# A change to a kernel

A Trainium2 kernel in raw Bass. Each change is traced through the code before it is run; then its result is given, and at the end why.

## The inputs

The reference program's inputs, by name, type and shape:

~~~text
x: float32 [2, 1024, 256]
ctx_768: float32 [2, 64, 192]
mask_BxS2_bk0: bool [2, 64]
L0_xattn_ln_x_g: float32 [192]
L0_xattn_ln_x_b: float32 [192]
L0_xattn_ln_l_g: float32 [256]
L0_xattn_ln_l_b: float32 [256]
L0_xattn_qn_g: float32 [64]
L0_xattn_kn_g: float32 [64]
L0_xattn_Wq: float32 [256, 256]
L0_xattn_Wkv: float32 [512, 192]
L0_xattn_Wlkv: float32 [512, 256]
L0_xattn_Wo: float32 [256, 256]
L0_xattn_bo: float32 [256]
L0_ffn_gate_w: float32 [8, 256]
L0_ffn_expert_gate: float32 [8, 704, 256]
L0_ffn_expert_up: float32 [8, 704, 256]
L0_ffn_expert_down: float32 [8, 256, 704]
L0_ffn_shared_gate: float32 [704, 256]
L0_ffn_shared_up: float32 [704, 256]
L0_ffn_shared_down: float32 [256, 704]
L1_xattn_Wq: float32 [256, 256]
L1_xattn_Wk: float32 [256, 192]
L1_xattn_Wv: float32 [256, 192]
L1_xattn_Wo: float32 [256, 256]
L1_xattn_bo: float32 [256]
L1_ffn_Wg: float32 [256, 8]
L1_ffn_W1: float32 [8, 256, 1024]
L1_ffn_b1: float32 [8, 1024]
L1_ffn_W2: float32 [8, 1024, 256]
L1_ffn_b2: float32 [8, 256]
~~~

## The kernel

This version passes the check below. Parts that the changes do not touch are left out, as marked.

~~~python
from contextlib import ExitStack
import numpy as np
import concourse.bass as bass
from concourse import mybir
ALU = mybir.AluOpType
ACT = mybir.ActivationFunctionType
AX = mybir.AxisListType
F32 = mybir.dt.float32
F32R = mybir.dt.float32r
BF16 = mybir.dt.bfloat16
I32 = mybir.dt.int32
U32 = mybir.dt.uint32
U8 = mybir.dt.uint8
ds = bass.ds
P = 128
B = 2
S = 1024
T = B * S
TILES = T // P
GT = 4
GROUPS = TILES // GT
GPB = GROUPS // B
D = 256
KC = D // P
C = 64
DC = 192
KX = 2
PX = DC // KX
H = 4
HD = 64
KT = S // P + 1
KEYS = KT * P
CTX0 = S
PIECE = KEYS // 3
BIG = 1.0e30
LN_EPS = 1e-5
RMS_EPS = 1e-8
RT_SHIFTED, RT_PICKED, RT_PADDED = 2, 17, 58
R1_GATES, R1_FLAGS, R1_CHOSEN = 2, 8, 25
UNITS = H * GT
E = 8
F = 704
FA = 384
FB = F - FA
FT = 6
FW = 2 * KC * F + FT * D
SHARED = TILES
LEAST = 2
ROUTED = 2 * T // P + LEAST * E
CHOSEN = T * 2 // E
CT = CHOSEN // P
# ... lines 52 to 55 left out
CUTS = 4
CUT = FW1 // CUTS
BITS = 30
ROUNDS = BITS // 2
XG = D + E
COUNT_FROM_ONE = "tx yst ys1 srch ev_d ev_a ring0 ring1 lgc h_s ye x1a y1e yb1 shf".split()
def ring_uses():
    uses, before, bank = {}, [0, 0], 0
    def use(key, b):
        uses[key] = b, before[b]
        before[b] += 1
        return 1 - b
# ... lines 68 to 80 left out
USES, RING = ring_uses()
def build(nc, ap, out):
    ctx = ExitStack()
    with ctx:
        def sb(name, shape, dt=F32, scope=ctx):
            return scope.enter_context(nc.sbuf_tensor(name, shape, dt))
        def sem(name):
            return ctx.enter_context(nc.semaphore(name))
        psum = ctx.enter_context(nc.psum_tensor("psum", [P, 8, 512], F32))
# ... lines 90 to 92 left out
        ident_r = sb("ident_r", [P, P], F32R)
        neg_half = sb("neg_half", [P, 4 * H * GT * 2])
        zeros = sb("zeros", [P, D])
        stat = sb("stat", [P, TILES, 6])
# ... lines 97 to 107 left out
        wo_l = sb("wo_l", [P, H, D], F32R, att)
        qk_gain = sb("qk_gain", [P, 2 * D], F32, att)
        bo = sb("bo", [P, D], F32, att)
        ln_g = sb("ln_g", [P, KC], F32, att)
# ... lines 112 to 118 left out
        lnl = sb("lnl", [P, GT, KC, P], F32R, prj)
        qkv = sb("qkv", [P, GT, 3 * D], F32, prj)
        sq = sb("sq", [P, 2, 2 * D], F32, prj)
        ssq = sb("ssq", [P, GT, 2 * H], F32, prj)
        rms = sb("rms", [P, GT, 2 * H], F32, prj)
        parts = sb("parts", [P, 2, 3 * H, P], F32R, prj)
        prj.close()
        raw = ExitStack()
        wqkv = sb("wqkv", [P, KC, 3 * D], F32, raw)
        wkvx = sb("wkvx", [PX, KX, 2 * D], F32, raw)
        wkvx_h = sb("wkvx_h", [PX, KX, 2 * D], F32R, raw)
        wkvx_l = sb("wkvx_l", [PX, KX, 2 * D], F32R, raw)
        wo = sb("wo", [P, H, D], F32, raw)
        xc = sb("xc", [P, DC], F32, raw)
        xcn = sb("xcn", [P, DC], F32, raw)
        cf = sb("cf", [PX, KX, P], F32, raw)
        ch = sb("ch", [PX, KX, P], F32R, raw)
        cl = sb("cl", [PX, KX, P], F32R, raw)
        lnx_g = sb("lnx_g", [PX, KX], F32, raw)
        lnx_b = sb("lnx_b", [PX, KX], F32, raw)
        ckv = sb("ckv", [P, 2 * D], F32, raw)
        csq = sb("csq", [P, D], F32, raw)
        cstat = sb("cstat", [P, 6], F32, raw)
        cmv = sb("cmv", [P, 2], F32, raw)
        crs = sb("crs", [P, 1], F32, raw)
        cms = sb("cms", [P, H], F32, raw)
        cparts = sb("cparts", [P, 2 * H, P], F32R, raw)
        mask_u8 = sb("mask_u8", [1, B * C], U8, raw)
        mask_f = sb("mask_f", [1, B * C], F32, raw)
        raw.close()
        act_ = ExitStack()
        qs = sb("qs", [P, H, GT * P], F32R, act_)
# ... lines 151 to 192 left out
        before = sb("before", [P, P], F32, moe)
# ... lines 194 to 279 left out
        rows1 = nc.dram_tensor("token_rows", [T, XG], F32, kind="Internal").ap()
        rows = nc.dram_tensor("expert_rows", [(ROUTED + TILES) * P, D], F32, kind="Internal").ap()
        results = nc.dram_tensor("expert_results", [(ROUTED + TILES) * P, D], F32, kind="Internal").ap()
        names = """x_in consts w_in ident0 ident1 identr cst stat_s aggr_s veps rstd_s xn_s xt_s tp lnf_s
            lnh_s lnl_s qkv_s raw_s sq_s ss_s rms0 rms_s nrm_s ng_s hi_s lo_s vh_s vl_s t12 ev_a
            ev_d wsp_h wsp_l mask_s c_dve c_act c_pool c_pe qs_s sc_s mx_s exp_s rc_s pt_s ph_s
            ring0 ring1 ol_s sr_s o_s oh_s y_s xb_s ones_s zero_s zeroed gw_in xs0_s tp0 xnT_s lg_s
            lgc rt rt_e rt_pe tbl scat wr_in ws_h ws_l tx xbi xh_s xl_s gu si_s h_s th hh_s hl_s yo
            ye yst got0 got1 out0 a1_in a1_h a1_l zk c1_pe c1_act c1_dve vsc xs1_s tp1 x1h x1l q1
            q1h q1l sc1 mx1 sb1 e1 sm1 rc1 pn1 pt1 p1h p1l o1 o1h o1l y1 x1a x1b v_in vs_hs vs_ls
            b_in k1c r1 r1_e srch cmpd cnt met own hots hot_pe found_s cnd shf best cns eno row1 ga0
            ga1 xe_t xe_hs xe_ls h1 gl_s gh_s gls gval_s y1e yb1 ys1 sadd""".split()
        s = {n: sem(n) for n in names}
# ... lines 293 to 295 left out
        def projected(engine, b):
            engine.wait_ge(s["vl_s"], (b + 1) * (GPB * GT))
            engine.wait_ge(s["ev_a"], 1 + (b + 1) * (GPB * 6))
            engine.wait_ge(s["ev_d"], 1 + (b + 1) * (GPB * 6))
        def attention_done(engine):
            for bank in range(2):
                engine.wait_ge(s[f"ring{bank}"], 1 + GROUPS * RING[bank])
        @block.sync
        def _(sp):
            for name in COUNT_FROM_ONE:
                sp.sem_inc(s[name], 1)
            for g in range(GROUPS):
                sp.dma_start(x[:, g * GT:(g + 1) * GT, :], x_tiled[:, g * GT:(g + 1) * GT, :]).then_inc(s["x_in"], 16)
# ... lines 309 to 312 left out
            sp.dma_start(ln_b[:], ap["ln_b"]).then_inc(s["consts"], 16)
            sp.dma_start(qk_gain[:], ap["qk_gain"].partition_broadcast(P)).then_inc(s["consts"], 16)
            sp.dma_start(bo[:], ap["bo0"].partition_broadcast(P)).then_inc(s["consts"], 16)
            sp.dma_start(mask_u8[:], ap["mask"]).then_inc(s["consts"], 16)
# ... lines 317 to 329 left out
            def load_block(m):
                sp.wait_ge(s["tx"], 1 + m + SHARED)
                sp.dma_start(xb[:], rows[ds(m * P, P), :]).then_inc(s["xbi"], 16)
# ... lines 333 to 355 left out
            sp.wait_ge(s["row1"], 32)
            with sp.Fori(1, E) as w:
                sp.wait_ge(s["vs_ls"], w * CUTS)
                sp.dma_start(v_raw[:], ap["experts1"][ds(w, 1)].rearrange("o p c -> p (o c)")).then_inc(s["v_in"], 16)
        @block.gpsimd
        def _(pool):
            pool.memset(zeros[:], 0.0).then_inc(s["zero_s"], 1)
            pool.memset(ident[:], 0.0).then_inc(s["ident0"], 1)
            pool.memset(neg_half[:], -0.5).then_inc(s["cst"], 1)
            pool.wait_ge(s["ident0"], 1)
            pool.affine_select(out=ident[:], in_=ident[:], compare_op=ALU.not_equal, fill=1.0, base=0,
                               pattern=[[-1, P]], channel_multiplier=1).then_inc(s["ident1"], 1)
            pool.memset(mask_rows[:], 0.0).then_inc(s["cst"], 1)
            pool.memset(first_row[:], 0.0).then_inc(s["cst"], 1)
            pool.wait_ge(s["cst"], 3)
            pool.memset(mask_rows[0:1, :, PIECE - P:], -BIG).then_inc(s["cst"], 1)
            pool.memset(first_row[0:1], 1.0).then_inc(s["cst"], 1)
            pool.wait_ge(s["consts"], 8 * 16)
            pool.tensor_scalar(qk_gain[:, 0:D], qk_gain[:, 0:D], HD ** -0.5, None, ALU.mult).then_inc(s["cst"], 1)
            pool.wait_ge(s["cst"], 6)
            pool.wait_ge(s["c_dve"], 2)
            pool.tensor_scalar(crs[:], cmv[:, 1:2], LN_EPS, None, ALU.add).then_inc(s["c_pool"], 1)
            pool.wait_ge(s["c_pool"], 1)
            pool.tensor_tensor(crs[:], crs[:], neg_half[:, 0:1], ALU.pow).then_inc(s["c_pool"], 1)
            def inverse_std(n):
                pool.wait_ge(s["aggr_s"], TILES * (n + 1))
                pool.tensor_scalar(rstd[:], mean_var[:, :, 1], LN_EPS, None, ALU.add).then_inc(s["veps"], 1)
                pool.wait_ge(s["veps"], n + 1)
                pool.tensor_tensor(rstd[:], rstd[:], neg_half[:, 0:TILES], ALU.pow).then_inc(s["rstd_s"], 1)
            pool.wait_ge(s["wsp_h"], 3)
            pool.tensor_tensor(wkvx_l[:], wkvx[:], wkvx_h[:].bitcast(F32), ALU.subtract).then_inc(s["wsp_l"], 1)
            pool.tensor_tensor(wqkv_l[:], wqkv[:], wqkv_h[:].bitcast(F32), ALU.subtract).then_inc(s["wsp_l"], 1)
            pool.tensor_tensor(wo_l[:], wo[:], wo_h[:].bitcast(F32), ALU.subtract).then_inc(s["wsp_l"], 1)
            pool.wait_ge(s["c_dve"], 6)
            pool.tensor_scalar(cms[:], cms[:], 1.0 / HD, RMS_EPS ** 2, ALU.mult, ALU.max).then_inc(s["c_pool"], 1)
            pool.wait_ge(s["c_pool"], 3)
            pool.tensor_tensor(cms[:], cms[:], neg_half[:, 0:H], ALU.pow).then_inc(s["c_pool"], 1)
            for n in range(2):
                inverse_std(n)
            pool.wait_ge(s["xn_s"], TILES)
            for t in range(TILES):
                pool.tensor_tensor(x[:, t, :], x[:, t, :], bo[:], ALU.add).then_inc(s["xb_s"], 1)
            with pool.Fori(0, B) as b:
                with pool.Fori(0, GPB) as gg:
                    g = b * GPB + gg
                    for t in range(GT):
                        pool.wait_ge(s["lnh_s"], g * GT + t + 1)
                        pool.tensor_tensor(lnl[:, t], lnf[:, t], lnh[:, t].bitcast(F32), ALU.subtract).then_inc(s["lnl_s"], 1)
                    pool.wait_ge(s["ss_s"], (g + 1) * GT)
                    pool.sem_inc(s["met"], 1)
                    pool.tensor_scalar(rms[:], ssq[:], 1.0 / HD, RMS_EPS ** 2, ALU.mult, ALU.max).then_inc(s["rms0"], 1)
                    pool.wait_ge(s["rms0"], g + 1)
                    pool.tensor_tensor(rms[:], rms[:], neg_half[:, 0:2 * H * GT].rearrange("p (t h) -> p t h", t=GT),
                                       ALU.pow).then_inc(s["rms_s"], 1)
                    for t in range(GT):
                        pool.wait_ge(s["nrm_s"], g * GT + t + 1)
                        pool.tensor_tensor(qkv[:, t, 0:2 * D], qkv[:, t, 0:2 * D], qk_gain[:], ALU.mult).then_inc(s["ng_s"], 1)
                        pool.wait_ge(s["vh_s"], g * GT + t + 1)
                        vt = v[:, ds(gg * GT + t, 1), :, :]
                        pool.tensor_tensor(vt[:, 0, :, HD:P], qkv[:, t, 2 * D:].rearrange("p (h d) -> p h d", h=H),
                                           vt[:, 0, :, 0:HD].bitcast(F32), ALU.subtract).then_inc(s["vl_s"], 1)
                with pool.Fori(0, GPB) as gg:
                    g = b * GPB + gg
                    for h in range(H):
                        pool.wait_ge(s["oh_s"], g * H + h + 1)
                        pool.tensor_tensor(oT_l[:, h, :], oT[:], oT_h[:, h, :].bitcast(F32), ALU.subtract).then_inc(s["ol_s"], 1)
            attention_done(pool)
            pool.memset(ones[:], 1.0).then_inc(s["ones_s"], 1)
            pool.memset(before[:], 1.0).then_inc(s["ones_s"], 1)
            pool.iota(favour[:], pattern=[[0, TILES], [-1, E]], base=E, channel_multiplier=0,
                      allow_small_or_imprecise_dtypes=True).then_inc(s["ones_s"], 1)
            pool.wait_ge(s["ones_s"], 3)
            pool.affine_select(out=before[:], in_=before[:], compare_op=ALU.is_ge, fill=0.0, base=-1,
                               pattern=[[1, P]], channel_multiplier=-1).then_inc(s["ones_s"], 1)
            inverse_std(2)
            def load_weights(w):
                pool.dma_start(w_raw[:], ap["experts0"][ds(w, 1)].rearrange("o p c -> p (o c)")).then_inc(s["wr_in"], 16)
            def split_weights(w, side):
                pool.wait_ge(s["wr_in"], 16 * (w + 1))
                pool.sem_inc(s["met"], 1)
                pool.tensor_copy(w_h[side][:], w_raw[:]).then_inc(s["ws_h"], 1)
                pool.wait_ge(s["ws_h"], w + 1)
                pool.tensor_tensor(w_l[side][:], w_raw[:], w_h[side][:].bitcast(F32), ALU.subtract).then_inc(s["ws_l"], 1)
                pool.wait_ge(s["ws_l"], w + 1)
# ... lines 440 to 451 left out
            with pool.Fori(0, (E - 2) // 2) as p:
                for side in range(2):
                    w = p * 2 + 2 + side
                    done = pool.value_load(table[0:1, 0, ds(w - 1, 1)], min_val=0, max_val=ROUTED)
                    pool.wait_ge(s["yo"], done + SHARED)
                    pool.sem_inc(s["met"], 1)
                    split_weights(w, side)
                    load_weights(w + 1)
            done = pool.value_load(table[0:1, 0, E - 1:E], min_val=0, max_val=ROUTED)
            pool.wait_ge(s["yo"], done + SHARED)
            pool.sem_inc(s["met"], 1)
            split_weights(E, 0)
            total = pool.value_load(table[0:1, 0, E + 1:E + 2], min_val=1, max_val=ROUTED)
            pool.wait_ge(s["yst"], 1 + total * 16)
            pool.sem_inc(s["met"], 1)
            for t in range(TILES):
                for k in range(2):
# ... lines 469 to 503 left out
            def gather(e, side):
                pool.tensor_copy(own[side][:], tokens[:, ds(e, 1), :].rearrange("p o t -> p (o t)")).then_inc(s["own"], 1)
                pool.wait_ge(s["own"], e + 1)
                pool.sem_inc(s["met"], 1)
                for t in range(CT):
                    pool.indirect_dma_start(
                        out=gathered[side][:, t, :], out_offset=None, in_=rows1,
                        in_offset=bass.IndirectOffsetOnAxis(ap=own[side][:, t:t + 1], axis=0),
                        bounds_check=T - 1, oob_is_err=False).then_inc(s[f"ga{side}"], 16)
# ... lines 513 to 515 left out
            def expert(e, side, last):
                pool.wait_ge(s["sadd"], 16 + e * (CT * 16))
                if not last:
                    pool.wait_ge(s["ys1"], 1 + e * CT)
                    pool.sem_inc(s["met"], 1)
                    gather(e + 1, 1 - side)
                pool.wait_ge(s["ys1"], 1 + (e + 1) * CT)
                pool.sem_inc(s["met"], 1)
                for t in range(CT):
                    pool.indirect_dma_start(
# ... lines 526 to 535 left out
        def _(act):
            def copy(o, i, name, n=1):
                act.activation(o, i, ACT.Copy).then_inc(s[name], n)
# ... lines 539 to 542 left out
            copy(wqkv_h[:], wqkv[:], "wsp_h")
            copy(wo_h[:], wo[:], "wsp_h")
            act.wait_ge(s["c_dve"], 5)
            copy(ch[:], cf[:], "c_act")
            act.wait_ge(s["c_pe"], 2)
            copy(ckv[:], psum[:, 1, :], "c_act")
            act.wait_ge(s["c_act"], 2)
            act.activation(csq[:], ckv[:, 0:D], ACT.Square).then_inc(s["c_act"], 1)
            copy(v[:, KT - 1, :, 0:HD], ckv[:, D:].rearrange("p (h d) -> p h d", h=H), "c_act")
            act.wait_ge(s["c_dve"], 9)
            khead = ckv[:, 0:D].rearrange("p (h d) -> p h d", h=H).unsqueeze(2).broadcast_to((P, H, 2, HD))
            copy(cparts[:, 0:H, :].rearrange("p h (r d) -> p h r d", r=2), khead, "c_act")
            act.wait_ge(s["c_pe"], 4)
            copy(kT[:, :, 0, CTX0:], psum[:, 2, :].rearrange("p (h k) -> p h k", h=H), "c_act")
            with act.Fori(0, B) as b:
                with act.Fori(0, GPB) as gg:
                    g = b * GPB + gg
                    for t in range(GT):
                        act.wait_ge(s["lnf_s"], (g * GT + t + 1) * KC)
                        copy(lnh[:, t], lnf[:, t], "lnh_s")
                    for t in range(GT):
                        act.wait_ge(s["qkv_s"], g * GT + t + 1)
                        copy(qkv[:, t, :], psum[:, 2 * (t % 2):2 * (t % 2) + 2, :].rearrange("p b c -> p (b c)")[:, 0:3 * D],
                             "raw_s")
                        act.wait_ge(s["raw_s"], g * GT + t + 1)
                        if t >= 2:
                            act.wait_ge(s["ss_s"], g * GT + t - 1)
                        act.activation(sq[:, t % 2, :], qkv[:, t, 0:2 * D], ACT.Square).then_inc(s["sq_s"], 1)
                        vt = v[:, ds(gg * GT + t, 1), :, 0:HD]
                        copy(vt[:, 0], qkv[:, t, 2 * D:].rearrange("p (h d) -> p h d", h=H), "vh_s")
                    def high_parts(t):
                        act.wait_ge(s["ng_s"], g * GT + t + 1)
                        if t >= 2:
                            act.wait_ge(s["t12"], g * 12 + 3 * (t - 1))
                        copy(parts[:, t % 2, 0:H, 0:HD], qkv[:, t, 0:D].rearrange("p (h d) -> p h d", h=H), "hi_s")
                        kk = qkv[:, t, D:2 * D].rearrange("p (h d) -> p h d", h=H).unsqueeze(2).broadcast_to((P, H, 2, HD))
                        copy(parts[:, t % 2, H:2 * H, :].rearrange("p h (r d) -> p h r d", r=2), kk, "hi_s")
                    def evacuate(t):
                        for c in range(3):
                            if (3 * t + c) % 2 == 0:
                                act.wait_ge(s["t12"], g * 12 + 3 * t + c + 1)
                                src = psum[:, 6, :].rearrange("p (h k) -> p h k", h=H)
                                cols = ds(gg * (GT * P) + t * P, P)
                                dst = qT[:, :, cols] if c == 0 else kT[:, :, c - 1, cols]
                                copy(dst, src, "ev_a")
                    high_parts(0)
                    for t in range(GT):
                        if t + 1 < GT:
                            high_parts(t + 1)
                        evacuate(t)
                with act.Fori(0, GPB) as gg:
                    g = b * GPB + gg
                    def exponentials(u):
                        act.wait_ge(s["mx_s"], g * UNITS + u + 1)
                        if u >= 3:
                            act.wait_ge(s["pt_s"], (g * UNITS + u - 2) * 3)
                        z = 3 * (u % 2)
                        act.activation(prob[:, u % 3, :].rearrange("p (c k) -> p c k", c=3), psum[:, z:z + 3, 0:PIECE],
                                       ACT.Exp, bias=neg_max[:, u:u + 1],
                                       accum_out=denom[:, u:u + 1]).then_inc(s["exp_s"], 1)
                    def chunk_high(u, c):
                        act.wait_ge(s["pt_s"], (g * UNITS + u) * 3 + c + 1)
                        n = min(4, KT - 4 * c)
                        copy(pT_h[:, 4 * c:4 * c + n, (u % GT) * P:(u % GT + 1) * P],
                             psum[:, 6 + USES["chunk", u, c][0], 0:n * P].rearrange("p (k c) -> p k c", k=n), "ph_s")
                    def repeated(h):
                        bank, _ = USES["reciprocals", h]
                        act.wait_ge(s["sr_s"], g * H + h + 1)
                        copy(rep_rd[:], psum[:, 6 + bank, :], f"ring{bank}")
                    def out_high(h):
                        bank, before = USES["result", h]
                        act.wait_ge(s[f"ring{bank}"], 1 + g * RING[bank] + before + 1)
                        copy(oT_h[:, h, :], oT[:], "oh_s")
# ... lines 616 to 629 left out
            def gate_logits(layer, xs0, xnT, logit):
                act.wait_ge(s["xn_s"], (3 if layer == 0 else 5) * TILES)
                with act.Fori(0, GROUPS) as g0:
                    g = g0 + layer * GROUPS
                    for t in range(GT):
                        copy(xs0[:, t, :], xn[:, ds(g0 * GT + t, 1), :].rearrange("p o d -> p (o d)"), "xs0_s")
                    for t in range(GT):
                        act.wait_ge(s["tp0"], g * GT + t + 1)
                        copy(xnT[:, t], psum[:, t, 0:D].rearrange("p (k c) -> p k c", k=KC), "xnT_s")
                    act.wait_ge(s["lg_s"], g * GT + GT)
                    copy(logit[:, ds(g0 * GT, GT), :], psum[:, 4, 0:GT * E].rearrange("p (t e) -> p t e", t=GT), "lgc")
# ... lines 641 to 643 left out
            def x_high(n):
                act.wait_ge(s["tx"], 1 + n + 1)
                copy(xbT_h[:], psum[:, 4, 0:D].rearrange("p (k c) -> p k c", k=KC), "xh_s")
            def silus(n):
                for c, (lo, hi) in enumerate(((0, FA), (FA, F))):
                    act.wait_ge(s["gu"], n * 4 + 2 * c + 1)
                    act.activation(silu[:, lo:hi], psum[:, 2 * c, 0:hi - lo], ACT.Silu).then_inc(s["si_s"], 1)
                x_high(n + 1)
            def hidden_high(n):
                for c in range(2):
                    act.wait_ge(s["th"], n * 2 + c + 1)
                    copy(hT_h[:, 3 * c:3 * c + 3, :], psum[:, 5 + c, 0:3 * P].rearrange("p (k c) -> p k c", k=3), "hh_s")
            def store_result(m):
                act.wait_ge(s["yo"], m + (SHARED + 1))
                act.wait_ge(s["yst"], 1 + m * 16)
                copy(y_sb[:], psum[:, 7, 0:D], "ye")
                act.wait_ge(s["ye"], m + (SHARED + 2))
                act.dma_start(results[ds(m * P, P), :], y_sb[:]).then_inc(s["yst"], 16)
# ... lines 662 to 691 left out
            for k in range(KC):
                for hh in range(2):
                    half = slice(hh * C, (hh + 1) * C)
                    head = 2 * k + hh
                    copy(kb_h[half, :, k, head * C:(head + 1) * C],
                         psum[half, 1, k * P:(k + 1) * P].rearrange("p (b c) -> p b c", b=B), "c1_act")
                    copy(vb_h[half, :, k, hh * HD:(hh + 1) * HD],
                         psum[half, 2, :].rearrange("p (b d) -> p b d", b=B)[:, :, head * HD:(head + 1) * HD], "c1_act")
            act.wait_ge(s["c1_dve"], 1 + 4 * KC)
            act.wait_ge(s["c1_act"], 5 + 4 * KC)
            act.wait_ge(s["xn_s"], 4 * TILES)
            with act.Fori(0, B) as b:
                with act.Fori(0, GPB) as gg:
# ... lines 705 to 712 left out
                    for k in range(KC):
                        act.wait_ge(s["q1"], g * KC + k + 1)
                        act.activation(q1_h[:, k, :], psum[:, 4 + k, :], ACT.Copy, scale=HD ** -0.5).then_inc(s["q1h"], 1)
                    for t in range(GT):
                        act.wait_ge(s["sb1"], g * GT + t + 1)
# ... lines 718 to 727 left out
            def rows_high(n, count):
                for t in range(CT):
                    act.wait_ge(s["xe_t"], n * CT + t + 1)
                    copy(xe_h[:, :, t * P:(t + 1) * P], psum[:, 6 + t % 2, 0:D].rearrange("p (k c) -> p k c", k=KC), "xe_hs")
            def weights_high(w, side):
                act.wait_ge(s["v_in"], 16 * (w + 1))
                for c in range(CUTS):
                    cols = slice(c * CUT, (c + 1) * CUT)
                    copy(v_h[side][:, cols], v_raw[:, cols], "vs_hs")
                    yield
# ... lines 738 to 760 left out
        def _(dve):
            def norm(n, src):
                for t in range(TILES):
                    dve.bn_stats(stat[:, t, :], src[:, t, :]).then_inc(s["stat_s"], 1)
                dve.wait_ge(s["stat_s"], TILES * (n + 1))
                for t in range(TILES):
                    dve.bn_aggr(mean_var[:, t, :], stat[:, t, :]).then_inc(s["aggr_s"], 1)
                dve.wait_ge(s["rstd_s"], n + 1)
                for t in range(TILES):
                    dve.tensor_scalar(xn[:, t, :], src[:, t, :], mean_var[:, t, 0:1], rstd[:, t:t + 1],
                                      ALU.subtract, ALU.mult).then_inc(s["xn_s"], 1)
# ... lines 772 to 783 left out
            dve.wait_ge(s["mask_s"], 1)
            dve.wait_ge(s["cst"], 5)
            for b in range(B):
                dve.tensor_scalar(mask_rows[0:1, b, PIECE - P + b * C:PIECE - P + (b + 1) * C], mask_f[:, b * C:(b + 1) * C], 1.0, BIG,
# ... lines 788 to 792 left out
            ck = ckv[:, 0:D].rearrange("p (h d) -> p h d", h=H)
            dve.tensor_tensor(ck, ck, cms[:].unsqueeze(2).broadcast_to((P, H, HD)), ALU.mult).then_inc(s["c_dve"], 1)
            dve.wait_ge(s["c_dve"], 7)
            dve.tensor_tensor(ckv[:, 0:D], ckv[:, 0:D], qk_gain[:, D:], ALU.mult).then_inc(s["c_dve"], 1)
            dve.wait_ge(s["c_act"], 4)
            dve.tensor_tensor(v[:, KT - 1, :, HD:], ckv[:, D:].rearrange("p (h d) -> p h d", h=H),
                              v[:, KT - 1, :, 0:HD].bitcast(F32), ALU.subtract).then_inc(s["c_dve"], 1)
            dve.wait_ge(s["c_act"], 5)
            khead = ck.unsqueeze(2).broadcast_to((P, H, 2, HD))
            dve.tensor_tensor(cparts[:, H:, :].rearrange("p h (r d) -> p h r d", r=2), khead,
                              cparts[:, 0:H, :].rearrange("p h (r d) -> p h r d", r=2).bitcast(F32),
                              ALU.subtract).then_inc(s["c_dve"], 1)
            dve.wait_ge(s["c_pe"], 4)
            dve.tensor_copy(kT[:, :, 1, CTX0:], psum[:, 3, :].rearrange("p (h k) -> p h k", h=H)).then_inc(s["c_dve"], 1)
            dve.wait_ge(s["x_in"], 16 * GROUPS)
            norm(0, x)
            dve.wait_ge(s["xn_s"], TILES)
            norm(1, xn)
            dve.wait_ge(s["xn_s"], 2 * TILES)
            with dve.Fori(0, B) as b:
                with dve.Fori(0, GPB) as gg:
                    g = b * GPB + gg
                    for t in range(GT):
                        dve.tensor_copy(xt[:, t, :], xn[:, ds(g * GT + t, 1), :].rearrange("p o d -> p (o d)")).then_inc(s["xt_s"], 1)
                    for t in range(GT):
                        dve.wait_ge(s["tp"], g * GT + t + 1)
                        for k in range(KC):
                            dve.tensor_scalar(lnf[:, t, k, :], psum[:, 4 + t, k * P:(k + 1) * P], ln_g[:, k:k + 1],
                                              ln_b[:, k:k + 1], ALU.mult, ALU.add).then_inc(s["lnf_s"], 1)
                    for t in range(GT):
                        dve.wait_ge(s["sq_s"], g * GT + t + 1)
                        dve.tensor_reduce(ssq[:, t, :], sq[:, t % 2, :].rearrange("p (h d) -> p h d", d=HD), AX.X,
                                          ALU.add).then_inc(s["ss_s"], 1)
                    dve.wait_ge(s["rms_s"], g + 1)
                    for t in range(GT):
                        qk = qkv[:, t, 0:2 * D].rearrange("p (h d) -> p h d", d=HD)
                        dve.tensor_tensor(qk, qk, rms[:, t, :].unsqueeze(2).broadcast_to((P, 2 * H, HD)),
                                          ALU.mult).then_inc(s["nrm_s"], 1)
                    def low_parts(t):
                        dve.wait_ge(s["hi_s"], (g * GT + t + 1) * 2)
                        dve.tensor_tensor(parts[:, t % 2, 0:H, HD:], qkv[:, t, 0:D].rearrange("p (h d) -> p h d", h=H),
                                          parts[:, t % 2, 0:H, 0:HD].bitcast(F32), ALU.subtract).then_inc(s["lo_s"], 1)
                        kk = qkv[:, t, D:2 * D].rearrange("p (h d) -> p h d", h=H).unsqueeze(2).broadcast_to((P, H, 2, HD))
                        dve.tensor_tensor(parts[:, t % 2, 2 * H:, :].rearrange("p h (r d) -> p h r d", r=2), kk,
                                          parts[:, t % 2, H:2 * H, :].rearrange("p h (r d) -> p h r d", r=2).bitcast(F32),
                                          ALU.subtract).then_inc(s["lo_s"], 1)
                    def evacuate(t):
                        for c in range(3):
                            if (3 * t + c) % 2:
                                dve.wait_ge(s["t12"], g * 12 + 3 * t + c + 1)
                                src = psum[:, 7, :].rearrange("p (h k) -> p h k", h=H)
                                cols = ds(gg * (GT * P) + t * P, P)
                                dst = qT[:, :, cols] if c == 0 else kT[:, :, c - 1, cols]
                                dve.tensor_copy(dst, src).then_inc(s["ev_d"], 1)
                    low_parts(0)
                    for t in range(GT):
                        if t + 1 < GT:
                            low_parts(t + 1)
                        evacuate(t)
                with dve.Fori(0, GPB) as gg:
                    g = b * GPB + gg
                    def maxima(u):
                        dve.wait_ge(s["sc_s"], g * UNITS + u + 1)
                        z = 3 * (u % 2)
                        dve.tensor_reduce(neg_max[:, u:u + 1], psum[:, z:z + 3, 0:PIECE],
                                          AX.XY, ALU.max, negate=True).then_inc(s["mx_s"], 1)
                    def reciprocals(u):
                        dve.wait_ge(s["exp_s"], g * UNITS + u + 1)
                        dve.reciprocal(rdenom[:, u:u + 1], denom[:, u:u + 1]).then_inc(s["rc_s"], 1)
                    def chunk_low(u, c):
                        bank, _ = USES["chunk", u, c]
                        n = min(4, KT - 4 * c)
                        cols = slice((u % GT) * P, (u % GT + 1) * P)
                        dve.wait_ge(s["ph_s"], (g * UNITS + u) * 3 + c + 1)
                        dve.tensor_tensor(pT_l[:, 4 * c:4 * c + n, cols],
                                          psum[:, 6 + bank, 0:n * P].rearrange("p (k c) -> p k c", k=n),
                                          pT_h[:, 4 * c:4 * c + n, cols].bitcast(F32), ALU.subtract).then_inc(s[f"ring{bank}"], 1)
                    def out_scaled(h):
                        bank, _ = USES["result", h]
                        r_bank, before = USES["reciprocals", h]
                        dve.wait_ge(s[f"ring{r_bank}"], 1 + g * RING[r_bank] + before + 1)
                        dve.wait_ge(s["o_s"], g * H + h + 1)
                        if h:
                            dve.wait_ge(s["ol_s"], g * H + h)
                        dve.tensor_tensor(oT[:], psum[:, 6 + bank, :], rep_rd[:], ALU.mult).then_inc(s[f"ring{bank}"], 1)
# ... lines 878 to 903 left out
            def step(ins):
                ins.then_inc(s["rt"], 1)
                steps[0] += 1
                dve.wait_ge(s["rt"], steps[0])
            def over_experts(a):
                return a[:].unsqueeze(2).broadcast_to((P, TILES, E))
            dve.wait_ge(s["lgc"], 1 + GROUPS)
            dve.wait_ge(s["ones_s"], 4)
            step(dve.tensor_reduce(mx[:], logit[:], AX.X, ALU.max))
            step(dve.tensor_tensor(logit[:], logit[:], over_experts(mx), ALU.subtract))
            dve.wait_ge(s["rt_e"], 1)
# ... lines 915 to 917 left out
            for k in range(2):
                step(dve.tensor_reduce(weight[k][:], logit[:], AX.X, ALU.max))
                step(dve.tensor_tensor(eq[:], logit[:], over_experts(weight[k]), ALU.is_equal))
                step(dve.tensor_tensor(eq[:], eq[:], favour[:], ALU.mult))
                step(dve.tensor_reduce(mx[:], eq[:], AX.X, ALU.max))
                step(dve.tensor_tensor(pick[k][:], eq[:], over_experts(mx), ALU.is_equal))
                if k == 0:
# ... lines 925 to 927 left out
            def running_totals(n, scan, totals):
                dve.wait_ge(s["rt_pe"], n)
                step(dve.tensor_copy(totals[:], psum[:, 6, 0:P].rearrange("p (t e) -> p t e", e=E)))
                step(dve.tensor_copy(scan[0][:], totals[:]))
                src, shift = 0, 1
                while shift < TILES:
                    a, o = scan[src], scan[1 - src]
                    dve.tensor_copy(o[:, 0:shift], a[:, 0:shift]).then_inc(s["rt"], 1)
                    steps[0] += 1
                    step(dve.tensor_tensor(o[:, shift:], a[:, shift:], a[:, 0:TILES - shift], ALU.add))
                    src, shift = 1 - src, shift * 2
                return scan[src], scan[1 - src]
            def tokens_before(sums, free, totals):
                step(dve.tensor_tensor(free[:], sums[:], totals[:], ALU.subtract))
                step(dve.tensor_tensor(free[:], psum[:, 5, 0:P].rearrange("p (t e) -> p t e", e=E), free[:], ALU.add))
                return free
# ... lines 944 to 947 left out
            step(dve.tensor_copy(blocks[:], blocks_i[:]))
            step(dve.tensor_scalar(blocks[:], blocks[:], float(LEAST), None, ALU.max))
            step(dve.memset(starts[0][:, 0:1], 0.0))
            step(dve.tensor_copy(starts[0][:, 1:], blocks[:]))
# ... lines 952 to 976 left out
            def x_low(n):
                dve.wait_ge(s["xh_s"], n + 1)
                dve.tensor_tensor(xbT_l[:], psum[:, 4, 0:D].rearrange("p (k c) -> p k c", k=KC), xbT_h[:].bitcast(F32),
                                  ALU.subtract).then_inc(s["xl_s"], 1)
            def hiddens(n):
                for c, (lo, hi) in enumerate(((0, FA), (FA, F))):
                    dve.wait_ge(s["si_s"], n * 2 + c + 1)
                    dve.wait_ge(s["gu"], n * 4 + 2 * c + 2)
                    dve.tensor_tensor(hid[:, lo:hi], psum[:, 2 * c + 1, 0:hi - lo], silu[:, lo:hi], ALU.mult).then_inc(s["h_s"], 1)
                x_low(n + 1)
            def hidden_low(n):
                for c in range(2):
                    dve.wait_ge(s["hh_s"], n * 2 + c + 1)
                    dve.tensor_tensor(hT_l[:, 3 * c:3 * c + 3, :], psum[:, 5 + c, 0:3 * P].rearrange("p (k c) -> p k c", k=3),
                                      hT_h[:, 3 * c:3 * c + 3, :].bitcast(F32), ALU.subtract).then_inc(s["hl_s"], 1)
            def add_shared(n):
                dve.wait_ge(s["yo"], n + 1)
                xg = x[:, ds(n, 1), :]
                dve.tensor_tensor(xg[:, 0], psum[:, 7, 0:D], xg[:, 0], ALU.add).then_inc(s["ye"], 1)
# ... lines 996 to 1030 left out
            for k in range(KC):
                for hh in range(2):
# ... lines 1033 to 1035 left out
                    dve.tensor_tensor(kb_l[half, :, k, cols], psum[half, 1, k * P:(k + 1) * P].rearrange("p (b c) -> p b c", b=B),
                                      kb_h[half, :, k, cols].bitcast(F32), ALU.subtract).then_inc(s["c1_dve"], 1)
                    cols = slice(hh * HD, (hh + 1) * HD)
                    dve.tensor_tensor(vb_l[half, :, k, cols],
                                      psum[half, 2, :].rearrange("p (b d) -> p b d", b=B)[:, :, head * HD:(head + 1) * HD],
                                      vb_h[half, :, k, cols].bitcast(F32), ALU.subtract).then_inc(s["c1_dve"], 1)
            with dve.Fori(0, B) as b:
                with dve.Fori(0, GPB) as gg:
# ... lines 1044 to 1049 left out
                    for k in range(KC):
                        dve.wait_ge(s["q1h"], g * KC + k + 1)
                        dve.scalar_tensor_tensor(out=q1_l[:, k, :], in0=psum[:, 4 + k, :], scalar=HD ** -0.5,
                                                 in1=q1_h[:, k, :].bitcast(F32), op0=ALU.mult, op1=ALU.subtract).then_inc(s["q1l"], 1)
                    def heads(a):
                        return a.rearrange("p (h c) -> p h c", h=H)
                    for t in range(GT):
                        dve.wait_ge(s["sc1"], g * GT + t + 1)
                        dve.tensor_reduce(m1[:, t, :], heads(psum[:, t, 0:H * C]), AX.X, ALU.max).then_inc(s["mx1"], 1)
                        dve.wait_ge(s["mx1"], g * GT + t + 1)
                        dve.tensor_tensor(heads(p1[:, t, :]), heads(psum[:, t, 0:H * C]),
# ... lines 1061 to 1088 left out
            def step1(ins):
                ins.then_inc(s["r1"], 1)
                r1[0] += 1
                dve.wait_ge(s["r1"], r1[0])
# ... lines 1093 to 1098 left out
            with dve.Fori(0, ROUNDS) as i:
# ... lines 1100 to 1114 left out
                dve.wait_ge(s["eno"], i + 1)
                dve.tensor_reduce(best[:], trial[:].rearrange("p j e -> p e j"), AX.X, ALU.max).then_inc(s["best"], 1)
                dve.wait_ge(s["best"], i + 1)
                dve.tensor_tensor(known[:], known[:], best[:], ALU.max).then_inc(s["srch"], 1)
            dve.wait_ge(s["srch"], 1 + ROUNDS)
            least = known[:].unsqueeze(1).broadcast_to((P, TILES, E))
# ... lines 1121 to 1125 left out
            def step(ins):
                step1(ins)
# ... lines 1128 to 1172 left out
            def rows_low(n):
                for t in range(CT):
                    cols = slice(t * P, (t + 1) * P)
                    dve.wait_ge(s["xe_hs"], n * CT + t + 1)
                    dve.tensor_tensor(xe_l[:, :, cols], psum[:, 6 + t % 2, 0:D].rearrange("p (k c) -> p k c", k=KC),
                                      xe_h[:, :, cols].bitcast(F32), ALU.subtract).then_inc(s["xe_ls"], 1)
            def weights_low(w, side, c):
                cols = slice(c * CUT, (c + 1) * CUT)
                dve.wait_ge(s["vs_hs"], w * CUTS + c + 1)
                dve.tensor_tensor(v_l[side][:, cols], v_raw[:, cols], v_h[side][:, cols].bitcast(F32), ALU.subtract).then_inc(s["vs_ls"], 1)
# ... lines 1183 to 1212 left out
        def _(pe):
            def products(o, pairs):
                for n, (l, r) in enumerate(pairs):
                    last = pe.matmul(o, l, r, start=n == 0, stop=n == len(pairs) - 1)
                return last
# ... lines 1218 to 1233 left out
            with pe.Fori(0, B) as b:
                with pe.Fori(0, GPB) as gg:
# ... lines 1236 to 1245 left out
                    for t in range(GT):
                        pe.wait_ge(s["lnl_s"], g * GT + t + 1)
                        if t >= 2:
                            pe.wait_ge(s["raw_s"], g * GT + t - 1)
                        z = 2 * (t % 2)
                        for bank, lo, hi in ((z, 0, 2 * D), (z + 1, 2 * D, 3 * D)):
# ... lines 1252 to 1284 left out
                    def ring_bank(*use):
                        bank, before = USES[use]
                        pe.wait_ge(s[f"ring{bank}"], 1 + g * RING[bank] + before)
                        return 6 + bank
                    def transposes(u, c):
                        pe.wait_ge(s["exp_s"], g * UNITS + u + 1)
                        bank = ring_bank("chunk", u, c)
                        n = min(4, KT - 4 * c)
                        for k in range(n):
                            last = pe.transpose(psum[:, bank, k * P:(k + 1) * P],
                                                prob[:, u % 3, (4 * c + k) * P:(4 * c + k + 1) * P], ident[:])
                        last.then_inc(s["pt_s"], 1)
                    def repeat_reciprocals(h):
                        pe.wait_ge(s["rc_s"], g * UNITS + (h + 1) * GT)
                        bank = ring_bank("reciprocals", h)
                        for t in range(GT):
                            last = pe.matmul(psum[:, bank, t * P:(t + 1) * P],
                                             rdenom[:, h * GT + t:h * GT + t + 1].broadcast_to((P, P)), ident[:],
                                             start=True, stop=True)
                        last.then_inc(s["sr_s"], 1)
                    def values(h, c):
                        if h == 0 and c == 0:
                            pe.wait_ge(s["vl_s"], (b + 1) * (GPB * GT))
                        bank = ring_bank("result", h) if c == 0 else 6 + USES["result", h][0]
                        chunk_bank, before = USES["chunk", h * GT + GT - 1, c]
                        pe.wait_ge(s[f"ring{chunk_bank}"], 1 + g * RING[chunk_bank] + before + 1)
                        for k in range(4 * c, min(4 * c + 4, KT)):
                            for part in (pT_h, pT_l):
                                last = pe.matmul(psum[:, bank, :], v[:, k, h, :], part[:, k, :],
                                                 start=k == 0 and part is pT_h, stop=k == KT - 1 and part is pT_l)
                        if c == 2:
                            last.then_inc(s["o_s"], 1)
# ... lines 1317 to 1351 left out
            def count_before(flags, before, ones):
                f = flags[:].rearrange("p t e -> p (t e)")
                pe.matmul(psum[:, 5, 0:P], before[:], f, start=True, stop=True)
                pe.matmul(psum[:, 6, 0:P], ones[:], f, start=True, stop=True).then_inc(s["rt_pe"], 1)
# ... lines 1356 to 1359 left out
            def x_transposed(n):
                pe.wait_ge(s["xbi"], (n + 1) * 16)
                for k in range(KC):
                    last = pe.transpose(psum[:, 4, k * P:(k + 1) * P], xb[:, k * P:(k + 1) * P], ident[:])
                last.then_inc(s["tx"], 1)
            def gate_up(n, side):
                wh, wl = w_h[side], w_l[side]
                pe.wait_ge(s["xl_s"], n + 1)
                for c, (lo, hi) in enumerate(((0, FA), (FA, F))):
                    pe.wait_ge(s["h_s"], 1 + n * 2)
                    for up in range(2):
                        cols = [slice((up * KC + k) * F + lo, (up * KC + k) * F + hi) for k in range(KC)]
                        products(psum[:, 2 * c + up, 0:hi - lo],
                                 [(a[:, k, :], w[:, cols[k]]) for k in range(KC)
                                  for a, w in ((xbT_h, wh), (xbT_h, wl), (xbT_l, wh))]).then_inc(s["gu"], 1)
                x_transposed(n + 1)
            def hidden_transposed(n):
                for c in range(2):
                    pe.wait_ge(s["h_s"], 1 + n * 2 + c + 1)
                    for k in range(3):
                        last = pe.transpose(psum[:, 5 + c, k * P:(k + 1) * P], hid[:, (3 * c + k) * P:(3 * c + k + 1) * P], ident[:])
                    last.then_inc(s["th"], 1)
            def down_products(n, side):
                wh, wl = w_h[side], w_l[side]
                pe.wait_ge(s["ye"], 1 + n)
                down = 2 * KC * F
                for c in range(2):
                    pe.wait_ge(s["hl_s"], n * 2 + c + 1)
                    for k in range(3 * c, 3 * c + 3):
                        for m, (a, w) in enumerate(((hT_h, wh), (hT_h, wl), (hT_l, wh))):
                            last = pe.matmul(psum[:, 7, 0:D], a[:, k, :], w[:, down + k * D:down + (k + 1) * D],
                                             start=k == 0 and m == 0, stop=k == FT - 1 and m == 2)
                last.then_inc(s["yo"], 1)
            def blocks_of_expert(first, more, side):
                gate_up(first, side)
                hidden_transposed(first)
                with pe.Fori(0, more) as i:
                    n = pe.snap(first + i + 1)
                    gate_up(n, side)
                    down_products(first + i, side)
                    hidden_transposed(n)
                down_products(first + more, side)
# ... lines 1402 to 1405 left out
            with pe.Fori(0, E // 2) as p:
                for side in (1, 0):
# ... lines 1408 to 1410 left out
                    pe.wait_ge(s["ws_l"], w + 1)
                    pe.sem_inc(s["met"], 1)
                    blocks_of_expert(pe.snap(first + SHARED), more, side)
            pe.wait_ge(s["a1_in"], 64)
# ... lines 1415 to 1485 left out
            def rows_transposed(n, side):
                pe.wait_ge(s[f"ga{side}"], (n // 2 + 1) * (CT * 16))
                for t in range(CT):
                    if t >= 2:
                        pe.wait_ge(s["xe_ls"], n * CT + t - 1)
                    for k in range(KC):
                        last = pe.transpose(psum[:, 6 + t % 2, k * P:(k + 1) * P], gathered[side][:, t, k * P:(k + 1) * P], ident[:])
                    last.then_inc(s["xe_t"], 1)
# ... lines 1494 to 1523 left out
def kernel(**inputs):
# ... lines 1525 to 1527 left out
    def chunked(w, n):
        return w.reshape(n, -1, w.shape[-1]).transpose(1, 0, 2)
    def columns(vec, n):
        return vec.reshape(n, -1).T
    def rows_first(w):
        e, r, m = w.shape
        return w.reshape(e, r // P, P, m).transpose(0, 2, 1, 3).reshape(e, P, -1)
    def expert_weights(i):
        gate, up, down = (np.concatenate([i[f"L0_ffn_shared_{n}"][None], i[f"L0_ffn_expert_{n}"]]).transpose(0, 2, 1)
                          for n in ("gate", "up", "down"))
        down = np.pad(down, ((0, 0), (0, FT * P - F), (0, 0)))
        return np.concatenate([rows_first(gate), rows_first(up), rows_first(down)], 2)
    wo = i["L0_xattn_Wo"].T.reshape(H, HD, D)
    arrays = {
        "x": i["x"].reshape(T, D),
# ... lines 1543 to 1545 left out
        "ln_g": columns(i["L0_xattn_ln_l_g"], KC), "ln_b": columns(i["L0_xattn_ln_l_b"], KC),
        "qk_gain": np.concatenate([i["L0_xattn_qn_g"]] * H + [i["L0_xattn_kn_g"]] * H),
        "bo0": i["L0_xattn_bo"],
        "wkvx": chunked(i["L0_xattn_Wkv"].T, KX),
# ... lines 1550 to 1563 left out
    ap = {k: nc.dram_tensor("in_" + k, a.shape, mybir.dt.from_np(a.dtype), kind="ExternalInput").ap() for k, a in arrays.items()}
    out = nc.dram_tensor("y", (T, D), F32, kind="ExternalOutput").ap()
# ... lines 1566 to 1569 left out
~~~

## The check

Each version is built for the chip and then run in the instruction-level simulator with its race detector on. The run must end, and the outputs must be finite and agree with the reference within bounds. A version can fail by a data race, a semaphore race, a deadlock, NaN or inf, wrong values, a read of memory that it has not written, or a refusal by the build. The simulator fills memory that was never written with NaN and refuses most reads of bytes that still belong to an earlier tile.

## Change 1, to the kernel above

~~~diff
--- before.py
+++ after.py
@@ -373,6 +373,8 @@
             pool.wait_ge(s["consts"], 8 * 16)
             pool.tensor_scalar(qk_gain[:, 0:D], qk_gain[:, 0:D], HD ** -0.5, None, ALU.mult).then_inc(s["cst"], 1)
             pool.wait_ge(s["cst"], 6)
+            pool.tensor_tensor(qk_gain[:, D:], qk_gain[:, D:], qk_gain[:, 0:D], ALU.mult).then_inc(s["cst"], 1)
+            pool.wait_ge(s["cst"], 7)
             pool.wait_ge(s["c_dve"], 2)
             pool.tensor_scalar(crs[:], cmv[:, 1:2], LN_EPS, None, ALU.add).then_inc(s["c_pool"], 1)
             pool.wait_ge(s["c_pool"], 1)
@@ -401,15 +403,18 @@
                     for t in range(GT):
                         pool.wait_ge(s["lnh_s"], g * GT + t + 1)
                         pool.tensor_tensor(lnl[:, t], lnf[:, t], lnh[:, t].bitcast(F32), ALU.subtract).then_inc(s["lnl_s"], 1)
-                    pool.wait_ge(s["ss_s"], (g + 1) * GT)
-                    pool.sem_inc(s["met"], 1)
-                    pool.tensor_scalar(rms[:], ssq[:], 1.0 / HD, RMS_EPS ** 2, ALU.mult, ALU.max).then_inc(s["rms0"], 1)
-                    pool.wait_ge(s["rms0"], g + 1)
-                    pool.tensor_tensor(rms[:], rms[:], neg_half[:, 0:2 * H * GT].rearrange("p (t h) -> p t h", t=GT),
-                                       ALU.pow).then_inc(s["rms_s"], 1)
-                    for t in range(GT):
+                    def reciprocal_rms(t):
+                        pool.wait_ge(s["ss_s"], g * GT + t + 1)
+                        pool.sem_inc(s["met"], 1)
+                        pool.tensor_scalar(rms[:, t, :], ssq[:, t, :], 1.0 / HD, RMS_EPS ** 2, ALU.mult, ALU.max).then_inc(s["rms0"], 1)
+                        pool.wait_ge(s["rms0"], g * GT + t + 1)
+                        pool.tensor_tensor(rms[:, t, :], rms[:, t, :], neg_half[:, 0:2 * H], ALU.pow).then_inc(s["rms_s"], 1)
+                    reciprocal_rms(0)
+                    for t in range(GT):
+                        if t + 1 < GT:
+                            reciprocal_rms(t + 1)
                         pool.wait_ge(s["nrm_s"], g * GT + t + 1)
-                        pool.tensor_tensor(qkv[:, t, 0:2 * D], qkv[:, t, 0:2 * D], qk_gain[:], ALU.mult).then_inc(s["ng_s"], 1)
+                        pool.tensor_tensor(qkv[:, t, D:2 * D], qkv[:, t, D:2 * D], qk_gain[:, D:], ALU.mult).then_inc(s["ng_s"], 1)
                         pool.wait_ge(s["vh_s"], g * GT + t + 1)
                         vt = v[:, ds(gg * GT + t, 1), :, :]
                         pool.tensor_tensor(vt[:, 0, :, HD:P], qkv[:, t, 2 * D:].rearrange("p (h d) -> p h d", h=H),
@@ -560,16 +565,15 @@
                     for t in range(GT):
                         act.wait_ge(s["lnf_s"], (g * GT + t + 1) * KC)
                         copy(lnh[:, t], lnf[:, t], "lnh_s")
-                    for t in range(GT):
+                    def raw(t):
                         act.wait_ge(s["qkv_s"], g * GT + t + 1)
-                        copy(qkv[:, t, :], psum[:, 2 * (t % 2):2 * (t % 2) + 2, :].rearrange("p b c -> p (b c)")[:, 0:3 * D],
-                             "raw_s")
-                        act.wait_ge(s["raw_s"], g * GT + t + 1)
+                        flat = psum[:, 2 * (t % 2):2 * (t % 2) + 2, :].rearrange("p b c -> p (b c)")
                         if t >= 2:
                             act.wait_ge(s["ss_s"], g * GT + t - 1)
-                        act.activation(sq[:, t % 2, :], qkv[:, t, 0:2 * D], ACT.Square).then_inc(s["sq_s"], 1)
+                        act.activation(sq[:, t % 2, :], flat[:, 0:2 * D], ACT.Square).then_inc(s["sq_s"], 1)
                         vt = v[:, ds(gg * GT + t, 1), :, 0:HD]
-                        copy(vt[:, 0], qkv[:, t, 2 * D:].rearrange("p (h d) -> p h d", h=H), "vh_s")
+                        copy(vt[:, 0], flat[:, 2 * D:3 * D].rearrange("p (h d) -> p h d", h=H), "vh_s")
+                        copy(qkv[:, t, :], flat[:, 0:3 * D], "raw_s")
                     def high_parts(t):
                         act.wait_ge(s["ng_s"], g * GT + t + 1)
                         if t >= 2:
@@ -585,7 +589,11 @@
                                 cols = ds(gg * (GT * P) + t * P, P)
                                 dst = qT[:, :, cols] if c == 0 else kT[:, :, c - 1, cols]
                                 copy(dst, src, "ev_a")
+                    raw(0)
+                    raw(1)
+                    raw(2)
                     high_parts(0)
+                    raw(3)
                     for t in range(GT):
                         if t + 1 < GT:
                             high_parts(t + 1)
@@ -819,12 +827,13 @@
                         for k in range(KC):
                             dve.tensor_scalar(lnf[:, t, k, :], psum[:, 4 + t, k * P:(k + 1) * P], ln_g[:, k:k + 1],
                                               ln_b[:, k:k + 1], ALU.mult, ALU.add).then_inc(s["lnf_s"], 1)
-                    for t in range(GT):
+                    def sums_of_squares(t):
                         dve.wait_ge(s["sq_s"], g * GT + t + 1)
                         dve.tensor_reduce(ssq[:, t, :], sq[:, t % 2, :].rearrange("p (h d) -> p h d", d=HD), AX.X,
                                           ALU.add).then_inc(s["ss_s"], 1)
-                    dve.wait_ge(s["rms_s"], g + 1)
-                    for t in range(GT):
+                    def rms_scaled(t):
+                        dve.wait_ge(s["raw_s"], g * GT + t + 1)
+                        dve.wait_ge(s["rms_s"], g * GT + t + 1)
                         qk = qkv[:, t, 0:2 * D].rearrange("p (h d) -> p h d", d=HD)
                         dve.tensor_tensor(qk, qk, rms[:, t, :].unsqueeze(2).broadcast_to((P, 2 * H, HD)),
                                           ALU.mult).then_inc(s["nrm_s"], 1)
@@ -844,8 +853,18 @@
                                 cols = ds(gg * (GT * P) + t * P, P)
                                 dst = qT[:, :, cols] if c == 0 else kT[:, :, c - 1, cols]
                                 dve.tensor_copy(dst, src).then_inc(s["ev_d"], 1)
+                    sums_of_squares(0)
+                    sums_of_squares(1)
+                    rms_scaled(0)
+                    sums_of_squares(2)
+                    rms_scaled(1)
                     low_parts(0)
-                    for t in range(GT):
+                    sums_of_squares(3)
+                    rms_scaled(2)
+                    low_parts(1)
+                    evacuate(0)
+                    rms_scaled(3)
+                    for t in range(1, GT):
                         if t + 1 < GT:
                             low_parts(t + 1)
                         evacuate(t)
~~~

### Trace

1. Hunks in order.
 - Pool set-up: new in-place product on `qk_gain[:, D:]`, with a seventh `cst`.
 - Pool projection loop: `rms` is computed per tile, so `rms0` and `rms_s` rise by GT per group instead of 1, as does this site's share of `met`. The gain multiply covers only `qkv[:, t, D:2 * D]`.
 - ACT: the body becomes `raw(t)`. Square and the V copy now read PSUM banks 0-3 (`flat`), and the `qkv` copy with `raw_s` comes last. `raw(3)` follows `high_parts(0)`.
 - DVE: `sums_of_squares` and `rms_scaled` become functions, the latter with a new wait on `raw_s`.
 - DVE order: the calls interleave with `low_parts` and `evacuate`.

2. Gain folding. Does any q or k lose a factor? A score is the sum over d of q·gq·s·k·gk, with s = HD**-0.5. The new `qk_gain[:, D:]` holds gk·(gq·s), since 0:D was scaled first. Both halves have H repeats of an HD vector, so columns h·64+d line up. Local k takes the whole product and local q none. Context k uses `ckv[:, 0:D], qk_gain[:, D:]`, so it takes the product too. Both key kinds meet an ungained q, and the scores agree apart from rounding.

3. Who orders the new write to `qk_gain[:, D:]`? Its read of 0:D follows `wait_ge(s["cst"], 6)`, which covers the scaling's increment. The DMA is behind `consts`. Pool then waits for 7, so the loop multiply reads finished bytes. The other reader is DVE's context product, behind `c_dve` 7, after DVE has used `cms`. Pool writes `cms` only after the `cst` 7 wait, with `c_pool` 3 and 4. The DVE wait for `cms` lies in lines 788 to 792, which are left out. The use of `cms` needs such a wait, and any wait that covers it also covers the new write. DVE's printed `cst` wait is for 5, and increments 1 to 5 are unchanged.

4. Pool counts, g=0. `reciprocal_rms(0)` waits `ss_s` 1, its scalar op makes `rms0` 1, the wait is for 1, and pow makes `rms_s` 1. Tile 3 gives 4. Group 1, tile 0: `ss_s` 5, `rms0` 5, `rms_s` 5. Last group (GROUPS = 4, g=3), tile 3: all 16. DVE waits `g * GT + t + 1`, the same numbers. Shapes are [P, 8] against `neg_half[:, 0:2 * H]`, also [P, 8]. No printed wait uses `met`, and both Pool and PE raise it.

5. Reuse of `rms` and `ssq`. Can Pool overwrite `rms[:, 0]` in group 1 while DVE reads group 0's? Pool waited for `nrm_s` 1 in group 0, and for 4 by its end. Can DVE overwrite `ssq[:, 0]` before Pool has read it? DVE waited for `rms_s` 1 through 4, each later than Pool's read of that slice. Writing `rms[:, t+1]` beside DVE's read of `rms[:, t]` touches separate columns.

6. ACT reads of PSUM. Tile 0 uses banks 0 and 1: `flat[:, 0:512]` is bank 0 and `512:768` is within bank 1. Tile 1 uses 2 and 3. ScalarE may read fp32 PSUM. Three instructions now read the banks, while PE for t=2 waits only for `raw_s` 1. Could Square or the V copy still be reading? The `raw_s` copy is issued last of the three, and the Trainium skill's PSUM page states that ScalarE's queue is strict FIFO, so its completion follows theirs. For t=3 the value is 2, likewise. In group 1, tiles 0 and 1 have no `raw_s` wait. PE needs `lnl_s` 5 there, which needs `lnh_s` 5, an ACT copy behind `raw(3)`. After the last group of a batch, the projected counts include ACT evacuations, also behind `raw(3)`. DVE reads none of banks 0-3 in this phase.

7. Data in `qkv`. Square and the V copy no longer need it. DVE's `rms_scaled(t)` changes it in place, and the old code had `raw_s` ordered before through `sq_s`; for the same tile's `sq_s` that no longer holds, since Square precedes the copy. The added `dve.wait_ge(s["raw_s"], g * GT + t + 1)` closes this. Pool's V subtraction reads `qkv[:, t, 2 * D:]`, and `vh_s` now precedes the copy: is it a race? Pool has first waited `nrm_s` t+1, which DVE raises after seeing `raw_s` t+1, so the bytes are there. The high half in `v` is covered by `vh_s`.

8. Q's consumers. ACT `high_parts(t)` waits `ng_s` t+1 although Pool no longer touches q. That increment follows Pool's `nrm_s` wait, which covers DVE's write of 0:2D. `low_parts(t)` on DVE waits `hi_s`, hence the same chain, so DVE's own read after write has a semaphore. For the next group's overwrite, the last transposes needed group 0's low parts, and ACT's evacuation waits for those. Pool's last V read precedes its next `lnl` instructions, whose results PE needs before `qkv_s`.

9. `sq` slots. Tile 2 reuses slot 0 and waits `ss_s` 1; tile 3 reuses slot 1 and waits 2. In group 1 the values are 5 and 6. Tile 0 of group 1 comes after DVE's new `lnf` work, which lies behind all of group 0's reductions.

10. Deadlock walk, g=0. ACT: raw 0, 1, 2, high 0, raw 3, high 1, evacuate 0, high 2, and so on. DVE: sums 0, 1, scale 0, sums 2, scale 1, low 0, sums 3, scale 2, low 1, evacuate 0, scale 3, low 2, evacuate 1, low 3, evacuate 2, 3.
 - ACT raw 0 and 1 give `sq_s` 2 and `raw_s` 2. DVE gives `ss_s` 2, Pool `rms_s` 2, DVE `nrm_s` 1, Pool `ng_s` 1.
 - Raw 2 needs `ss_s` 1 and PE's tile 2, which needs `raw_s` 1. It gives `sq_s` 3.
 - High 0 needs `ng_s` 1, which does not depend on raw 3. Raw 3 then needs `ss_s` 2 and PE's tile 3, with `raw_s` 2.
 - DVE low 0 needs `hi_s` 2; sums 3 needs `sq_s` 4, from raw 3, which never waits for low 0.
 - Pool's reciprocal 2 comes after `nrm_s` 1 and needs `ss_s` 3; reciprocal 3 comes after `nrm_s` 2 and needs `ss_s` 4. DVE supplies each before asking for `rms_s` 3 or 4.
 - Low 1 needs `hi_s` 4; high 1 needs `ng_s` 2, from scale 1. DVE's evacuate 0 needs `t12` 2.
 Does PE issue any t12 transpose before tile 3's projection? Those lines are partly left out; ACT reaches raw 3 without t12, and DVE's first t12 wait is later.

11. Middle and tail. Scale 3 needs `raw_s` 4 and `rms_s` 4, both available without low 2. High 2 waits `t12` 3, which frees `parts` slot 0; low 2 follows its `hi_s` 6. Low 3 needs `hi_s` 8, behind `t12` 6. DVE performs evacuate 1 before low 3, so bank 7 is free for transpose 5, and ACT's evacuate 1 frees bank 6. The loop from 1 calls low 2, evacuate 1, low 3, evacuate 2, evacuate 3: every index once.

12. No fault follows from the printed lines. The riskiest new access is DVE's in-place scaling of `qkv[:, t]` after a Square that now comes before the copy; the added `raw_s` wait closes it. Next is PE's reuse of banks 0-3 behind the last of three ACT reads, closed by ACT's order. The forecast is that the version passes, with small doubt left by the omitted PE lines.

Verdict before the run: it passes the check (chance of passing: 88 in 100).

### Result

The version passed the check.

## Why change 1 passed

A near version deadlocked:

~~~text
DeadlockException: Deadlock detected!
simulate(): machine quiescent with 10 timeline(s) still parked — deadlock:
  Core 0: ACT waits for PL, PL waits for DVE, DVE waits for ACT.
  The program has branches, so an instruction said to be still to come may never run.
  Core 0: ACT is stuck at I-1119 (Activation, kernel.py:540): ng_s (Sem124) is 0 and must be >= 1. PL I-309 (TensorTensor, kernel.py:414) would add 1, but comes 3 instructions after I-304, where PL is stuck; 3 more instructions would add to it.
[cut]
~~~

From that version to this one:

~~~diff
--- before.py
+++ after.py
@@ -404,5 +404,5 @@
                         pool.wait_ge(s["lnh_s"], g * GT + t + 1)
                         pool.tensor_tensor(lnl[:, t], lnf[:, t], lnh[:, t].bitcast(F32), ALU.subtract).then_inc(s["lnl_s"], 1)
-                    for t in range(GT):
+                    def reciprocal_rms(t):
                         pool.wait_ge(s["ss_s"], g * GT + t + 1)
                         pool.sem_inc(s["met"], 1)
@@ -410,5 +410,8 @@
                         pool.wait_ge(s["rms0"], g * GT + t + 1)
                         pool.tensor_tensor(rms[:, t, :], rms[:, t, :], neg_half[:, 0:2 * H], ALU.pow).then_inc(s["rms_s"], 1)
-                    for t in range(GT):
+                    reciprocal_rms(0)
+                    for t in range(GT):
+                        if t + 1 < GT:
+                            reciprocal_rms(t + 1)
                         pool.wait_ge(s["nrm_s"], g * GT + t + 1)
                         pool.tensor_tensor(qkv[:, t, D:2 * D], qkv[:, t, D:2 * D], qk_gain[:, D:], ALU.mult).then_inc(s["ng_s"], 1)
~~~

The easiest place to break is the cycle across engines made when ACT puts `high_parts(0)` before `raw(3)`. ACT then waits for `ng_s` 1 before it can raise `sq_s` to 4, and DVE can reach `ss_s` 4 only after that.

In the near version Pool ran `for t in range(GT)` over the whole reciprocal block. It therefore needed `ss_s` 4 before the first gain multiply. The message fits this, though the part shown does not name the semaphore that Pool waits for: ACT stuck with `ng_s` at 0, needing 1, and PL I-309 three instructions after I-304, where Pool is stuck. The message says DVE waits for ACT. The wait is likely `hi_s` 2 in `low_parts(0)`, which stands before `sums_of_squares(3)`; the text shown does not name it.

This version has `reciprocal_rms(0)`, then `reciprocal_rms(t + 1)` inside the gain loop. Before `ng_s` 1 Pool now needs only `ss_s` 2 and `nrm_s` 1. `raw(0)`, `raw(1)`, the first two sums and `rms_scaled(0)` supply these. ACT passes `high_parts(0)`, `raw(3)` runs, and `reciprocal_rms(3)` gets `ss_s` 4 after `nrm_s` 2.

The deciding rule comes from the code: each engine's stream is in order, so no wait may need an increment that lies behind itself. On the data side `dve.wait_ge(s["raw_s"], g * GT + t + 1)` covers the copy directly; `sq_s` of the same tile alone no longer implies it.

The trace in hindsight. Step 10 decided it: it gave Pool's interleaved order, with reciprocal 2 after `nrm_s` 1 and reciprocal 3 after `nrm_s` 2, and showed that high 0 does not depend on raw 3. The recount agrees. Step 3 leaned on the `cms` wait in left-out lines, and step 10 left open PE's order of t12 transposes against tile 3's projection. The simulator run completed with both in place. Step 6 inferred completion order from the skill's strict FIFO for ScalarE, which speaks of the queue; the run passed the race detector but settles nothing about the chip there.

To carry over. When one engine's per-tile loop is interleaved so that a late tile's producer stands behind an early tile's consumer, check that every engine in the chain emits the early tile's result before it waits for the last tile's input.
